# Transformer layer: normalised attention followed by a ternary feed-forward block with residuals

A Trainium2 kernel in raw Bass, and a series of changes to it. Each change is traced through the code, then its result is given.

The kernel runs 17 pipeline steps, 0 to 16, on four of its five engine streams: steps 0 to 7 begin attention for the eight groups and step 8 finishes it, steps 8 to 15 begin the feed-forward part, and step 16 finishes it. `run_steps` traces most steps singly and puts steps 2 to 5 and 9 to 12 into `Fori` loops whose two-step bodies are traced once with a register `i`. The sync engine loads each group into one of the two `xs` slots. The vector engine computes statistics into `mv`, `nmean` and `var2`, Pool takes the powers and writes the normalised tile `xn`, and the tensor engine transposes it for the projections. The scalar engine makes most of the fp16 high parts, the exponentials and the GELU. Counting semaphores such as `norm_stats`, `xn_ready`, `t_done`, `xhi_ready` and `xlo_ready` order every hand-over between engines.

## The inputs

The reference program's inputs, by name, type and shape:

~~~text
L0_attn_x: float32 [8, 512, 128]
L0_attn_W: float32 [384, 128]
L0_attn_b: float32 [384]
L0_ffn_w_up: float32 [512, 128]
L0_ffn_w_down: float32 [128, 512]
~~~

## The kernel

This version passes the check below.

~~~python
from contextlib import ExitStack
import concourse.bass as bass
from concourse import mybir
P = 128
F32 = mybir.dt.float32
F16 = mybir.dt.float16
ALU = mybir.AluOpType
ACT = mybir.ActivationFunctionType
AX = mybir.AxisListType
LN_EPS = 1e-5
RMS_EPS = 1e-8
S_N = 2.0**12
S_W = 2.0**12
S_M = 2.0**8
S_P = 2.0**12
S_V = 2.0**8
S_H = 2.0**8
LN_S_P = 8.317766166719343
def build(nc, x_d, w_d, bcol_d, bv_d, wup_d, wdn_d, out_d):
    GROUPS, TOKENS, D = x_d.shape
    F = wup_d.shape[1]
    TILES = TOKENS // P
    FC = F // P
    P_SPLIT = TILES - 1
    H_SPLIT = FC - 1
    assert D == P and w_d.shape == (P, 3, D) and FC == 4 and TILES == 4 and GROUPS == 8
    x_v = x_d.rearrange("g (p t) d -> g p (t d)", t=TILES)
    out_v = out_d.rearrange("g (p t) d -> g p (t d)", t=TILES)
    with ExitStack() as ctx:
        def sb(name, shape, dt=F32):
            return ctx.enter_context(nc.sbuf_tensor(name, shape, dt))
        def psum(name, shape, dt=F32):
            return ctx.enter_context(nc.psum_tensor(name, shape, dt))
        def sem(name):
            return ctx.enter_context(nc.semaphore(name))
        x = sb("x", [P, GROUPS, TILES * D])
        w_nat = sb("w_nat", [P, 3, D])
        b_col = sb("b_col", [P, 3])
        b_v = sb("b_v", [P, D])
        bk_sel = sb("bk_sel", [P, P])
        ffn_w = sb("ffn_w", [P, 2, F])
        part = sb("part", [P, P])
        b_abs = sb("b_abs", [P, 3])
        mcol = sb("mcol", [P, 1])
        diag = sb("diag", [P, 4])
        tot = sb("tot", [P, 3])
        wsum = sb("wsum", [P, 2])
        rcp = sb("rcp", [P, 4])
        akq = sb("akq", [P, 1])
        scl = sb("scl", [P, 8])
        ident = sb("ident", [P, P])
        ones = sb("ones", [P, P])
        big = sb("big", [P, TOKENS], F16)
        m_hi = sb("m_hi", [P, P], F16)
        m_lo = sb("m_lo", [P, P], F16)
        wv_hi = sb("wv_hi", [P, P], F16)
        wv_lo = sb("wv_lo", [P, P], F16)
        c_hi = sb("c_hi", [P, P], F16)
        c_lo = sb("c_lo", [P, P], F16)
        c_mix = sb("c_mix", [P, P], F16)
        bv_hi = sb("bv_hi", [P, P], F16)
        bv_lo = sb("bv_lo", [P, P], F16)
        bv_mix = sb("bv_mix", [P, P], F16)
        t_gt = sb("t_gt", [P, 2, F], F16)
        t_lt = sb("t_lt", [P, 2, F], F16)
        tern = sb("tern", [P, 2, F], F16)
        tern32 = sb("tern32", [P, D])
        xs = sb("xs", [P, 2, TILES * D])
        bn = sb("bn", [P, 2, TILES, 6])
        mv = sb("mv", [P, 2, TILES, 2])
        nmean = sb("nmean", [P, 2, TILES])
        var2 = sb("var2", [P, 2, 2, TILES])
        root = sb("root", [P, 2, 2, TILES])
        den = sb("den", [P, 2, TILES])
        rstd = sb("rstd", [P, 2, TILES])
        p_half = sb("p_half", [P, 2, TILES])
        m_half = sb("m_half", [P, TILES])
        xn = sb("xn", [P, 2, TILES * D])
        xT_hi = sb("xT_hi", [P, 2, TOKENS], F16)
        xT_lo = sb("xT_lo", [P, 2, TOKENS], F16)
        kq_hi = sb("kq_hi", [P, TOKENS], F16)
        kq_lo = sb("kq_lo", [P, TOKENS], F16)
        nmax = sb("nmax", [P, TILES])
        nbias = sb("nbias", [P, TILES])
        prob = sb("prob", [P, P_SPLIT, TOKENS])
        prob32 = sb("prob32", [P, 2, TOKENS])
        p_hi = sb("p_hi", [P, 2, P_SPLIT, TOKENS], F16)
        p_lo = sb("p_lo", [P, 2, P_SPLIT, TOKENS], F16)
        psums = sb("psums", [P, TILES])
        rsums = sb("rsums", [P, TILES])
        v_s = sb("v_s", [P, 2, TILES, D])
        v_hi = sb("v_hi", [P, 2, P_SPLIT, D], F16)
        v_lo = sb("v_lo", [P, 2, P_SPLIT, D], F16)
        h = sb("h", [P, H_SPLIT, TOKENS])
        h32 = sb("h32", [P, 2, TOKENS])
        h_hi = sb("h_hi", [P, 2, H_SPLIT, TOKENS], F16)
        h_lo = sb("h_lo", [P, 2, H_SPLIT, TOKENS], F16)
        sq = sb("sq", [P, FC, TOKENS])
        sqs = sb("sqs", [P, 2, TOKENS])
        meansq = sb("meansq", [P, TILES])
        rms = sb("rms", [P, TILES])
        rmsd = sb("rmsd", [P, TILES])
        rrms = sb("rrms", [P, TILES])
        psT = psum("psT", [P, TOKENS])
        psV = psum("psV", [P, TILES, D])
        psS = [psum(f"psS{i}", [P, TOKENS]) for i in range(4)]
        psO = psum("psO", [P, TILES, D])
        psQ = psum("psQ", [P, TOKENS])
        psW = psQ
        w_loaded = sem("w_loaded")
        bcol_loaded = sem("bcol_loaded")
        bv_loaded = sem("bv_loaded")
        up_loaded = sem("up_loaded")
        dn_loaded = sem("dn_loaded")
        x_loaded = sem("x_loaded")
        xs_loaded = [sem("xs_loaded_even"), sem("xs_loaded_odd")]
        consts_ready = sem("consts_ready")
        ident_ready = sem("ident_ready")
        prep = sem("prep")
        pe_prep = sem("pe_prep")
        act_prep = sem("act_prep")
        rcp_ready = sem("rcp_ready")
        wsum_ready = sem("wsum_ready")
        wsum_total = sem("wsum_total")
        tern_step = sem("tern_step")
        bn_done = sem("bn_done")
        stats_ready = sem("stats_ready")
        pool_a = sem("pool_a")
        pool_b = sem("pool_b")
        norm_stats = sem("norm_stats")
        root_ready = sem("root_ready")
        den_ready = sem("den_ready")
        rstd_ready = sem("rstd_ready")
        xn_ready = sem("xn_ready")
        t_done = sem("t_done")
        xhi_ready = sem("xhi_ready")
        xlo_ready = sem("xlo_ready")
        k_done = sem("k_done")
        kqhi_ready = sem("kqhi_ready")
        kqlo_ready = sem("kqlo_ready")
        v_done = sem("v_done")
        scores_done = sem("scores_done")
        max_done = sem("max_done")
        bias_ready = sem("bias_ready")
        exp_done = sem("exp_done")
        phi_ready = sem("phi_ready")
        plo_ready = sem("plo_ready")
        rsum_ready = sem("rsum_ready")
        vs_ready = sem("vs_ready")
        vhi_ready = sem("vhi_ready")
        vlo_ready = sem("vlo_ready")
        pv_done = sem("pv_done")
        x2_ready = sem("x2_ready")
        up_done = sem("up_done")
        gelu_done = sem("gelu_done")
        hhi_act = sem("hhi_act")
        hhi_dve = sem("hhi_dve")
        hlo_ready = sem("hlo_ready")
        sq_ready = sem("sq_ready")
        sqs_ready = sem("sqs_ready")
        q_done = sem("q_done")
        meansq_ready = sem("meansq_ready")
        rms_ready = sem("rms_ready")
        rrms_ready = sem("rrms_ready")
        down_done = sem("down_done")
        x3_ready = sem("x3_ready")
        stored = sem("stored")
        pool_gate = sem("pool_gate")
        dve_gate = sem("dve_gate")
        sp_gate = sem("sp_gate")
        EXP_SCALE, OUT_SCALE, M_SCALE, V_SCALE, T_UP, T_DN, NT_UP, NT_DN = range(8)
        A_END, B_END = GROUPS, 2 * GROUPS
        LOOPS = ((2, 6), (GROUPS + 1, GROUPS + 5))
        def after_first(g, i):
            return g >= 1 or not isinstance(i, int)
        def run_steps(eng, step):
            s = 0
            while s <= B_END:
                loop = [b for a, b in LOOPS if a == s]
                if loop:
                    with eng.Fori(0, loop[0] - s - 1, 2) as i:
                        step(s, i)
                        step(s + 1, i)
                    s = loop[0]
                else:
                    step(s, 0)
                    s += 1
        FFN_POOL = "nr01"
        HI_ON_ACT = (0, 2)
        def h_chunk(s, c):
            return h[:, c, :] if c < H_SPLIT else h32[:, s % 2, :]
        block = ctx.enter_context(nc.Block())
        @block.sync
        def _(sp):
            sp.dma_start(xs[:, 0, :], x_v[0]).then_inc(xs_loaded[0], 16)
            sp.dma_start(w_nat[:, :, :], w_d).then_inc(w_loaded, 16)
            sp.dma_start(xs[:, 1, :], x_v[1]).then_inc(xs_loaded[1], 16)
            sp.wait_ge(dn_loaded, 16)
            sp.wait_ge(xs_loaded[1], 16)
            sp.dma_start(x[:, :, :], x_d.rearrange("g (p t) d -> p g (t d)", t=TILES)).then_inc(x_loaded, 16)
            with sp.Fori(2, GROUPS - 1, 2) as i:
                for u in range(2):
                    sp.wait_ge(xn_ready, i + u - 1)
                    sp.sem_inc(sp_gate, 1)
                    sp.dma_start(xs[:, u, :], x_v[bass.ds(i + u, 1)].rearrange("g p n -> p (g n)")
                                 ).then_inc(xs_loaded[u], 16)
            with sp.Fori(0, GROUPS - 1, 2) as i:
                for u in range(2):
                    sp.wait_ge(xn_ready, i + u + GROUPS - 1)
                    sp.sem_inc(sp_gate, 1)
                    sp.wait_ge(x2_ready, i + u + 1)
                    sp.sem_inc(sp_gate, 1)
                    sp.dma_start(xs[:, u, :], x[:, bass.ds(i + u, 1), :].rearrange("p g n -> p (g n)")
                                 ).then_inc(xs_loaded[u], 16)
            with sp.Fori(0, GROUPS, 1) as i:
                sp.wait_ge(x3_ready, i + 2)
                sp.dma_start(out_v[bass.ds(i, 1)].rearrange("g p n -> p g n"),
                             x[:, bass.ds(i, 1), :]).then_inc(stored, 16)
            sp.wait_ge(stored, 16 * GROUPS)
        @block.scalar
        def _(act):
            act.dma_start(b_col[:, :], bcol_d).then_inc(bcol_loaded, 16)
            act.wait_ge(consts_ready, 1)
            for row in (0, 64):
                act.dma_start(b_v[row:row + 1, :], bv_d).then_inc(bv_loaded, 16)
            act.dma_start(ffn_w[:, 0, :], wup_d).then_inc(up_loaded, 16)
            act.dma_start(ffn_w[:, 1, :], wdn_d).then_inc(dn_loaded, 16)
            act.wait_ge(prep, 8)
            nc.scalar.activation(m_hi[:, :], psS[0][:, 0:P], ACT.Identity,
                                 scale=scl[:, M_SCALE:M_SCALE + 1])
            nc.scalar.activation(c_hi[:, :], psS[0][:, P:2 * P], ACT.Identity,
                                 scale=scl[:, M_SCALE:M_SCALE + 1]).then_inc(act_prep, 1)
            def value_heads():
                act.wait_ge(bv_loaded, 32)
                nc.scalar.activation(bv_hi[:, :], b_v[:, :], ACT.Identity,
                                     scale=scl[:, V_SCALE:V_SCALE + 1])
                nc.scalar.activation(wv_hi[:, :], w_nat[:, 2, :], ACT.Identity,
                                     scale=scl[:, V_SCALE:V_SCALE + 1]).then_inc(act_prep, 1)
            def x_head(n, i):
                act.wait_ge(t_done, n + 1 + i)
                nc.scalar.copy(xT_hi[:, n % 2, :], psT[:, :]).then_inc(xhi_ready, 1)
            def kq_head(n, i):
                act.wait_ge(k_done, n + 1 + i)
                nc.scalar.mul(kq_hi[:, :], psT[:, :], 1.0 / (S_N * S_M)).then_inc(kqhi_ready, 1)
            def exp(s, i, j):
                act.wait_ge(bias_ready, 2 * (s + i) + j // 2 + 1)
                if s >= 1 and j < P_SPLIT:
                    act.wait_ge(plo_ready, P_SPLIT * (s - 1 + i) + j + 1)
                    if j == 0:
                        act.wait_ge(rsum_ready, s + i)
                out = prob[:, j, :] if j < P_SPLIT else prob32[:, s % 2, :]
                nc.scalar.activation(out, psS[j][:, :], ACT.Exp, bias=nbias[:, j:j + 1],
                                     scale=scl[:, EXP_SCALE:EXP_SCALE + 1],
                                     accum_out=psums[:, j:j + 1]).then_inc(exp_done, 1)
            def p_head(s, i, j):
                act.wait_ge(exp_done, 4 * (s + i) + j + 1)
                nc.scalar.copy(p_hi[:, s % 2, j, :], prob[:, j, :]).then_inc(phi_ready, 1)
            def v_head(s, i):
                act.wait_ge(vs_ready, s + 1 + i)
                nc.scalar.copy(v_hi[:, s % 2, :, :], v_s[:, s % 2, 0:P_SPLIT, :]).then_inc(vhi_ready, 1)
            def gelu(s, i, c):
                g = s - GROUPS
                act.wait_ge(up_done, 4 * (g + i) + c + 1)
                if g >= 1 and c < H_SPLIT:
                    act.wait_ge(hlo_ready, H_SPLIT * (g - 1 + i) + c + 1)
                nc.scalar.activation(h_chunk(s, c), psS[c][:, :], ACT.Gelu, scale=1.0 / S_N).then_inc(gelu_done, 1)
            def h_head_and_square(s, i, c):
                g = s - GROUPS
                act.wait_ge(gelu_done, 4 * (g + i) + c + 1)
                if c in HI_ON_ACT:
                    nc.scalar.mul(h_hi[:, s % 2, c, :], h[:, c, :], S_H).then_inc(hhi_act, 1)
                if g >= 1 and c % 2 == 0:
                    act.wait_ge(sqs_ready, 2 * (g - 1 + i) + c // 2 + 1)
                nc.scalar.square(sq[:, c, :], h_chunk(s, c)).then_inc(sq_ready, 1)
            def step(s, i):
                if s == 0:
                    x_head(0, 0)
                    value_heads()
                    kq_head(0, 0)
                if s + 1 < B_END:
                    x_head(s + 1, i)
                if s < A_END:
                    exp(s, i, 0)
                    exp(s, i, 1)
                    if s + 1 < A_END:
                        kq_head(s + 1, i)
                    p_head(s, i, 0)
                    exp(s, i, 2)
                    p_head(s, i, 1)
                    exp(s, i, 3)
                    p_head(s, i, 2)
                    v_head(s, i)
                elif s < B_END:
                    gelu(s, i, 0)
                    for c in range(1, FC):
                        gelu(s, i, c)
                        h_head_and_square(s, i, c - 1)
                    h_head_and_square(s, i, FC - 1)
            run_steps(act, step)
        @block.gpsimd
        def _(pool):
            nc.gpsimd.memset(b_v[:, :], 0.0).then_inc(consts_ready, 1)
            nc.gpsimd.memset(p_half[:, :, :], 0.5)
            nc.gpsimd.memset(m_half[:, :], -0.5).then_inc(pool_b, 1)
            nc.gpsimd.memset(ident[:, :], 0.0).then_inc(pool_a, 1)
            pool.wait_ge(pool_a, 1)
            nc.gpsimd.affine_select(out=ident[:, :], in_=ident[:, :], compare_op=ALU.not_equal, fill=1.0,
                                    base=0, pattern=[[-1, P]], channel_multiplier=1).then_inc(ident_ready, 1)
            pool.wait_ge(pool_b, 1)
            def roots(n, i):
                u = n % 2
                pool.wait_ge(norm_stats, n + 1 + i)
                if n < GROUPS:
                    nc.gpsimd.tensor_tensor(rstd[:, u, :], var2[:, u, 1, :], m_half[:, :],
                                            ALU.pow).then_inc(pool_b, 1)
                else:
                    nc.gpsimd.tensor_tensor(root[:, u, :, :], var2[:, u, :, :], p_half[:, :, :],
                                            ALU.pow).then_inc(root_ready, 1)
            def apply_norm(n, i):
                u = n % 2
                if n >= 2:
                    pool.wait_ge(t_done, n - 1 + i)
                if n >= GROUPS:
                    pool.wait_ge(rstd_ready, n - GROUPS + 1 + i)
                else:
                    pool.wait_ge(pool_b, n + 2 + i)
                pool.sem_inc(pool_gate, 1)
                for t in range(TILES):
                    last = nc.gpsimd.tensor_scalar(xn[:, u, t * D:(t + 1) * D], xs[:, u, t * D:(t + 1) * D],
                                                   nmean[:, u, t:t + 1], rstd[:, u, t:t + 1], ALU.add, ALU.mult)
                last.then_inc(xn_ready, 1)
            def p_rest(s, i, j):
                pool.wait_ge(phi_ready, P_SPLIT * (s + i) + j + 1)
                nc.gpsimd.tensor_tensor(p_lo[:, s % 2, j, :], prob[:, j, :], p_hi[:, s % 2, j, :],
                                        ALU.subtract).then_inc(plo_ready, 1)
            def add_squares(s, i, k):
                g = s - GROUPS
                pool.wait_ge(sq_ready, 4 * (g + i) + 2 * k + 2)
                if g >= 1 and k == 0:
                    pool.wait_ge(q_done, g + i)
                nc.gpsimd.tensor_tensor(sqs[:, k, :], sq[:, 2 * k, :], sq[:, 2 * k + 1, :],
                                        ALU.add).then_inc(sqs_ready, 1)
            def root_meansq(s, i):
                g = s - GROUPS
                pool.wait_ge(meansq_ready, g + 2 + i)
                nc.gpsimd.tensor_tensor(rms[:, :], meansq[:, :], p_half[:, 0, :], ALU.pow).then_inc(rms_ready, 1)
            def step(s, i):
                if s == 0:
                    for n in range(2):
                        roots(n, 0)
                        apply_norm(n, 0)
                if s + 2 < B_END:
                    roots(s + 2, i)
                if s + 2 < A_END:
                    apply_norm(s + 2, i)
                if s < A_END:
                    p_rest(s, i, 0)
                    if s + 2 >= A_END:
                        apply_norm(s + 2, i)
                    p_rest(s, i, 1)
                    p_rest(s, i, 2)
                elif s < B_END:
                    for what in FFN_POOL:
                        if what == "r" and s > A_END:
                            root_meansq(s - 1, i)
                        if what == "n" and s + 2 < B_END:
                            apply_norm(s + 2, i)
                        if what in "01":
                            add_squares(s, i, int(what))
                else:
                    root_meansq(s - 1, i)
            run_steps(pool, step)
        @block.vector
        def _(dve):
            def x_at(n, i):
                slot = n % GROUPS
                if isinstance(i, int):
                    return x[:, slot + i, :]
                return x[:, bass.ds(slot + i, 1), :].rearrange("p a n -> p (a n)")
            def token_stats(n, i):
                u = n % 2
                dve.wait_ge(xs_loaded[u], 16 * (n // 2) + 16 + 8 * i)
                for t in range(TILES):
                    last = nc.vector.bn_stats(bn[:, u, t, :], xs[:, u, t * D:(t + 1) * D])
                last.then_inc(bn_done, 1)
            def combine_stats(n, i):
                u = n % 2
                if n >= 2:
                    dve.wait_ge(xn_ready, n - 1 + i)
                dve.wait_ge(bn_done, n + 1 + i)
                dve.sem_inc(dve_gate, 1)
                for t in range(TILES):
                    last = nc.vector.bn_aggr(mv[:, u, t, :], bn[:, u, t, :])
                last.then_inc(stats_ready, 1)
            def norm_inputs(n, i):
                u = n % 2
                dve.wait_ge(stats_ready, n + 1 + i)
                var = mv[:, u, :, 1]
                nc.vector.tensor_scalar(nmean[:, u, :], mv[:, u, :, 0], -1.0, None, ALU.mult)
                nc.vector.tensor_scalar(var2[:, u, 0, :], var, S_N**-2, None, ALU.mult)
                nc.vector.tensor_scalar(var2[:, u, 1, :], var, LN_EPS, S_N**-2, ALU.add,
                                        ALU.mult).then_inc(norm_stats, 1)
            def x_rest(n, i):
                dve.wait_ge(xhi_ready, n + 1 + i)
                nc.vector.scalar_tensor_tensor(out=xT_lo[:, n % 2, :], in0=psT[:, :], scalar=1.0,
                                               in1=xT_hi[:, n % 2, :], op0=ALU.mult,
                                               op1=ALU.subtract).then_inc(xlo_ready, 1)
            dve.sem_inc(meansq_ready, 1)
            dve.sem_inc(rms_ready, 1)
            dve.sem_inc(x3_ready, 1)
            nc.vector.memset(part[:, :], 0.0)
            nc.vector.memset(bk_sel[:, :], 0.0)
            nc.vector.memset(ones[:, :], 1.0)
            nc.vector.memset(c_mix[:, :], 0.0)
            nc.vector.memset(bv_mix[:, :], 0.0).then_inc(prep, 1)
            nc.vector.memset(big[:, :], S_N)
            dve.wait_ge(prep, 1)
            dve.wait_ge(bcol_loaded, 16)
            nc.vector.tensor_scalar(b_abs[:, :], b_col[:, :], -1.0, None, ALU.mult)
            nc.vector.tensor_copy(bk_sel[:, 0:1], b_col[:, 1:2])
            nc.vector.tensor_copy(bk_sel[:, 64:65], b_col[:, 1:2]).then_inc(prep, 1)
            dve.wait_ge(prep, 2)
            nc.vector.tensor_tensor(b_abs[:, :], b_abs[:, :], b_col[:, :], ALU.max)
            token_stats(0, 0)
            dve.wait_ge(w_loaded, 16)
            nc.vector.tensor_reduce(part[:, 0:3], w_nat[:, :, :], AX.X, ALU.max,
                                    apply_absolute_value=True).then_inc(prep, 1)
            combine_stats(0, 0)
            dve.wait_ge(prep, 3)
            nc.vector.tensor_tensor(part[:, 0:3], part[:, 0:3], b_abs[:, :], ALU.max).then_inc(prep, 1)
            token_stats(1, 0)
            norm_inputs(0, 0)
            dve.wait_ge(pe_prep, 1)
            nc.vector.reduce_max(mcol[:, :], psW[:, 0:P], AX.X).then_inc(prep, 1)
            combine_stats(1, 0)
            dve.wait_ge(prep, 5)
            nc.vector.tensor_scalar(diag[:, 0:3], ident[:, 0:3], mcol[:, 0:1], None, ALU.mult).then_inc(prep, 1)
            norm_inputs(1, 0)
            dve.wait_ge(pe_prep, 2)
            nc.vector.tensor_scalar(tot[:, 0:3], psW[:, P:P + 3], 1e-30, None, ALU.max).then_inc(prep, 1)
            dve.wait_ge(prep, 7)
            nc.vector.reciprocal(rcp[:, 0:3], tot[:, 0:3]).then_inc(rcp_ready, 1)
            nc.vector.tensor_scalar(scl[:, EXP_SCALE:EXP_SCALE + 1], tot[:, 0:1], tot[:, 1:2],
                                    1.0 / (D * S_N), ALU.mult, ALU.mult)
            nc.vector.tensor_scalar(scl[:, OUT_SCALE:OUT_SCALE + 1], tot[:, 2:3], 1.0 / (S_P * S_V), None,
                                    ALU.mult)
            dve.wait_ge(rcp_ready, 1)
            nc.vector.tensor_scalar(scl[:, M_SCALE:M_SCALE + 1], rcp[:, 0:1], rcp[:, 1:2], S_M, ALU.mult, ALU.mult)
            nc.vector.tensor_scalar(scl[:, V_SCALE:V_SCALE + 1], rcp[:, 2:3], S_W, None,
                                    ALU.mult).then_inc(prep, 1)
            dve.wait_ge(prep, 8)
            dve.wait_ge(act_prep, 1)
            nc.vector.scalar_tensor_tensor(out=m_lo[:, :], in0=psS[0][:, 0:P], scalar=scl[:, M_SCALE:M_SCALE + 1],
                                           in1=m_hi[:, :], op0=ALU.mult, op1=ALU.subtract)
            nc.vector.scalar_tensor_tensor(out=c_mix[64:65, :], in0=psS[0][64:65, P:2 * P],
                                           scalar=scl[64:65, M_SCALE:M_SCALE + 1],
                                           in1=c_hi[64:65, :], op0=ALU.mult, op1=ALU.subtract)
            nc.vector.tensor_copy(c_mix[0:1, :], c_hi[0:1, :]).then_inc(prep, 1)
            x_rest(0, 0)
            dve.wait_ge(act_prep, 2)
            nc.vector.scalar_tensor_tensor(out=bv_mix[64:65, :], in0=b_v[64:65, :],
                                           scalar=scl[64:65, V_SCALE:V_SCALE + 1],
                                           in1=bv_hi[64:65, :], op0=ALU.mult, op1=ALU.subtract)
            nc.vector.tensor_copy(bv_mix[0:1, :], bv_hi[0:1, :])
            nc.vector.scalar_tensor_tensor(out=wv_lo[:, :], in0=w_nat[:, 2, :],
                                           scalar=scl[:, V_SCALE:V_SCALE + 1],
                                           in1=wv_hi[:, :], op0=ALU.mult, op1=ALU.subtract).then_inc(prep, 1)
            def weight_sums():
                dve.wait_ge(up_loaded, 16)
                nc.vector.tensor_reduce(wsum[:, 0:1], ffn_w[:, 0, :], AX.X, ALU.add, apply_absolute_value=True)
                dve.wait_ge(dn_loaded, 16)
                nc.vector.tensor_reduce(wsum[:, 1:2], ffn_w[:, 1, :], AX.X,
                                        ALU.add, apply_absolute_value=True).then_inc(wsum_ready, 1)
            def ternary_weights():
                dve.wait_ge(wsum_total, 1)
                nc.vector.tensor_scalar(scl[:, T_UP:T_DN + 1], psQ[:, 0:2], 0.5 / (F * D), None, ALU.mult)
                nc.vector.tensor_scalar(scl[:, NT_UP:NT_DN + 1], psQ[:, 0:2], -0.5 / (F * D), None,
                                        ALU.mult).then_inc(tern_step, 1)
                dve.wait_ge(tern_step, 1)
                for k in range(2):
                    src = ffn_w[:, k, :]
                    nc.vector.tensor_scalar(t_gt[:, k, :], src, scl[:, T_UP + k:T_UP + k + 1], None, ALU.is_gt)
                    last = nc.vector.tensor_scalar(t_lt[:, k, :], src, scl[:, NT_UP + k:NT_UP + k + 1], None,
                                                   ALU.is_lt)
                last.then_inc(tern_step, 1)
                dve.wait_ge(tern_step, 2)
                nc.vector.tensor_tensor(tern[:, :, :], t_gt[:, :, :], t_lt[:, :, :],
                                        ALU.subtract).then_inc(tern_step, 1)
                dve.wait_ge(tern_step, 3)
                nc.vector.tensor_scalar(tern32[:, :], tern[:, 1, H_SPLIT * D:FC * D], S_H, None,
                                        ALU.mult).then_inc(tern_step, 1)
            def kq_rest(n, i):
                dve.wait_ge(kqhi_ready, n + 1 + i)
                nc.vector.scalar_tensor_tensor(out=kq_lo[:, :], in0=psT[:, :], scalar=1.0 / (S_N * S_M),
                                               in1=kq_hi[:, :], op0=ALU.mult,
                                               op1=ALU.subtract).then_inc(kqlo_ready, 1)
            def maximum(s, i, j):
                n = 4 * (s + i) + j + 1
                dve.wait_ge(scores_done, n)
                nc.vector.tensor_reduce(nmax[:, j:j + 1], psS[j][:, :], AX.X, ALU.max,
                                        negate=True).then_inc(max_done, 1)
            def exp_bias(s, i, k):
                dve.wait_ge(max_done, 4 * (s + i) + 2 * k + 2)
                nc.vector.tensor_scalar(nbias[:, 2 * k:2 * k + 2], nmax[:, 2 * k:2 * k + 2], scl[:, EXP_SCALE:EXP_SCALE + 1],
                                        LN_S_P, ALU.mult, ALU.add).then_inc(bias_ready, 1)
            def divide_values(s, i):
                dve.wait_ge(exp_done, 4 * (s + i) + 4)
                nc.vector.reciprocal(rsums[:, :], psums[:, :]).then_inc(rsum_ready, 1)
                dve.wait_ge(rsum_ready, s + 1 + i)
                dve.wait_ge(v_done, s + 1 + i)
                nc.vector.scalar_tensor_tensor(
                    out=v_s[:, s % 2, :, :], in0=psV[:, :, :], scalar=S_V * S_P / (S_N * S_W),
                    in1=rsums[:, :].unsqueeze(2).to_broadcast([P, TILES, D]),
                    op0=ALU.mult, op1=ALU.mult).then_inc(vs_ready, 1)
            def v_rest(s, i):
                dve.wait_ge(vhi_ready, s + 1 + i)
                nc.vector.tensor_tensor(v_lo[:, s % 2, :, :], v_s[:, s % 2, 0:P_SPLIT, :], v_hi[:, s % 2, :, :],
                                        ALU.subtract).then_inc(vlo_ready, 1)
            def add_attention(s, i):
                if s == 0:
                    dve.wait_ge(x_loaded, 16)
                dve.wait_ge(pv_done, s + 1 + i)
                xg = x_at(s, i)
                nc.vector.scalar_tensor_tensor(out=xg, in0=psO[:, :, :].rearrange("p t d -> p (t d)"),
                                               scalar=scl[:, OUT_SCALE:OUT_SCALE + 1], in1=xg,
                                               op0=ALU.mult, op1=ALU.add).then_inc(x2_ready, 1)
            def norm_reciprocal(n, i):
                u = n % 2
                dve.wait_ge(root_ready, n - GROUPS + 1 + i)
                nc.vector.scalar_tensor_tensor(out=den[:, u, :], in0=root[:, u, 1, :], scalar=RMS_EPS,
                                               in1=root[:, u, 0, :], op0=ALU.mult,
                                               op1=ALU.add).then_inc(den_ready, 1)
                dve.wait_ge(den_ready, n - GROUPS + 1 + i)
                nc.vector.reciprocal(rstd[:, u, :], den[:, u, :]).then_inc(rstd_ready, 1)
            def h_head(s, i, c):
                g = s - GROUPS
                dve.wait_ge(gelu_done, 4 * (g + i) + c + 1)
                nc.vector.tensor_scalar(h_hi[:, s % 2, c, :], h[:, c, :], S_H, None, ALU.mult).then_inc(hhi_dve, 1)
            def h_rest(s, i, c):
                g = s - GROUPS
                if c in HI_ON_ACT:
                    dve.wait_ge(hhi_act, len(HI_ON_ACT) * (g + i) + HI_ON_ACT.index(c) + 1)
                else:
                    dve.wait_ge(hhi_dve, (H_SPLIT - len(HI_ON_ACT)) * (g + i) + c // 2 + 1)
                nc.vector.scalar_tensor_tensor(out=h_lo[:, s % 2, c, :], in0=h[:, c, :], scalar=S_H,
                                               in1=h_hi[:, s % 2, c, :], op0=ALU.mult,
                                               op1=ALU.subtract).then_inc(hlo_ready, 1)
            def mean_square(s, i):
                g = s - GROUPS
                dve.wait_ge(q_done, g + 1 + i)
                if after_first(g, i):
                    dve.wait_ge(rms_ready, g + i + 1)
                nc.vector.tensor_scalar(meansq[:, :], psQ[:, 0:TILES], 1.0 / F, None, ALU.mult).then_inc(meansq_ready, 1)
            def rms_reciprocal(s, i):
                g = s - GROUPS
                dve.wait_ge(rms_ready, g + 2 + i)
                nc.vector.tensor_scalar(rmsd[:, :], rms[:, :], RMS_EPS, S_H, ALU.add, ALU.mult).then_inc(rrms_ready, 1)
                dve.wait_ge(rrms_ready, 2 * (g + i) + 1)
                nc.vector.reciprocal(rrms[:, :], rmsd[:, :]).then_inc(rrms_ready, 1)
            def add_ffn(s, i):
                g = s - GROUPS
                dve.wait_ge(rrms_ready, 2 * (g + i) + 2)
                dve.wait_ge(down_done, g + 1 + i)
                xg = x_at(s, i)
                for t in range(TILES):
                    last = nc.vector.scalar_tensor_tensor(
                        out=xg[:, t * D:(t + 1) * D], in0=psO[:, t, :], scalar=rrms[:, t:t + 1],
                        in1=xg[:, t * D:(t + 1) * D], op0=ALU.mult, op1=ALU.add)
                last.then_inc(x3_ready, 1)
            def step(s, i):
                if s == 0:
                    kq_rest(0, 0)
                    token_stats(2, 0)
                    combine_stats(2, 0)
                    norm_inputs(2, 0)
                if s + 1 < B_END:
                    x_rest(s + 1, i)
                if s < A_END:
                    maximum(s, i, 0)
                    maximum(s, i, 1)
                    exp_bias(s, i, 0)
                    maximum(s, i, 2)
                    maximum(s, i, 3)
                    exp_bias(s, i, 1)
                    if s + 2 >= GROUPS:
                        norm_reciprocal(s + 2, i)
                    token_stats(s + 3, i)
                    if s + 1 < A_END:
                        kq_rest(s + 1, i)
                    divide_values(s, i)
                    combine_stats(s + 3, i)
                    v_rest(s, i)
                    norm_inputs(s + 3, i)
                    if s >= 1:
                        add_attention(s - 1, i)
                    if s == 0:
                        weight_sums()
                    if s == 1:
                        ternary_weights()
                elif s < B_END:
                    if s == A_END:
                        add_attention(A_END - 1, 0)
                    if s + 3 < B_END:
                        token_stats(s + 3, i)
                    h_rest(s, i, 0)
                    if s + 3 < B_END:
                        combine_stats(s + 3, i)
                    if s > A_END:
                        mean_square(s - 1, i)
                    if s + 2 < B_END:
                        norm_reciprocal(s + 2, i)
                    h_head(s, i, 1)
                    h_rest(s, i, 1)
                    if s + 3 < B_END:
                        norm_inputs(s + 3, i)
                    if s > A_END:
                        rms_reciprocal(s - 1, i)
                    h_rest(s, i, 2)
                    if s > A_END:
                        add_ffn(s - 1, i)
                else:
                    mean_square(s - 1, i)
                    rms_reciprocal(s - 1, i)
                    add_ffn(s - 1, i)
            run_steps(dve, step)
        @block.tensor
        def _(pe):
            pe.wait_ge(prep, 4)
            pe.wait_ge(ident_ready, 1)
            nc.tensor.transpose(psW[:, 0:P], part[:, :], ident[:, :]).then_inc(pe_prep, 1)
            nc.tensor.matmul(psS[0][:, 0:P], w_nat[:, 1, :], w_nat[:, 0, :], start=True, stop=True)
            nc.tensor.matmul(psS[0][:, P:2 * P], bk_sel[:, :], w_nat[:, 0, :], start=True, stop=True)
            pe.wait_ge(prep, 6)
            nc.tensor.matmul(psW[:, P:P + 3], ones[:, :], diag[:, 0:3], start=True, stop=True).then_inc(pe_prep, 1)
            def transposes(n, i):
                pe.wait_ge(xn_ready, n + 1 + i)
                if n >= 1:
                    pe.wait_ge(xlo_ready, n + i)
                    if n <= GROUPS:
                        pe.wait_ge(kqlo_ready, n + i)
                for t in range(TILES):
                    last = nc.tensor.transpose(psT[:, t * P:(t + 1) * P], xn[:, n % 2, t * D:(t + 1) * D],
                                               ident[:, :])
                last.then_inc(t_done, 1)
            def project_keys(n, i):
                pe.wait_ge(xlo_ready, n + 1 + i)
                nc.tensor.matmul(psT[:, :], m_hi[:, :], xT_hi[:, n % 2, :], start=True, stop=False)
                nc.tensor.matmul(psT[:, :], m_hi[:, :], xT_lo[:, n % 2, :], start=False, stop=False)
                nc.tensor.matmul(psT[:, :], m_lo[:, :], xT_hi[:, n % 2, :], start=False, stop=False)
                nc.tensor.matmul(psT[:, :], c_mix[:, :], big[:, :], start=False, stop=True).then_inc(k_done, 1)
            def project_values(n, i):
                if n >= 1:
                    pe.wait_ge(vs_ready, n + i)
                for t in range(TILES):
                    hi = xT_hi[:, n % 2, t * P:(t + 1) * P]
                    lo = xT_lo[:, n % 2, t * P:(t + 1) * P]
                    nc.tensor.matmul(psV[:, t, :], hi, wv_hi[:, :], start=True, stop=False)
                    nc.tensor.matmul(psV[:, t, :], hi, wv_lo[:, :], start=False, stop=False)
                    nc.tensor.matmul(psV[:, t, :], lo, wv_hi[:, :], start=False, stop=False)
                    last = nc.tensor.matmul(psV[:, t, :], big[:, 0:P], bv_mix[:, :], start=False, stop=True)
                last.then_inc(v_done, 1)
            def scores(s, i):
                pe.wait_ge(kqlo_ready, s + 1 + i)
                for j in range(TILES):
                    if s >= 1:
                        pe.wait_ge(exp_done, 4 * (s - 1 + i) + j + 1)
                    hi = kq_hi[:, j * P:(j + 1) * P]
                    lo = kq_lo[:, j * P:(j + 1) * P]
                    nc.tensor.matmul(psS[j][:, :], hi, xT_hi[:, s % 2, :], start=True, stop=False)
                    nc.tensor.matmul(psS[j][:, :], hi, xT_lo[:, s % 2, :], start=False, stop=False)
                    nc.tensor.matmul(psS[j][:, :], lo, xT_hi[:, s % 2, :], start=False,
                                     stop=True).then_inc(scores_done, 1)
            def weigh_values(s, i):
                pe.wait_ge(vlo_ready, s + 1 + i)
                pe.wait_ge(plo_ready, P_SPLIT * (s + i + 1))
                pe.wait_ge(exp_done, TILES * (s + i + 1))
                if after_first(s, i):
                    pe.wait_ge(x2_ready, s + i)
                u = s % 2
                for t in range(TILES):
                    for j in range(P_SPLIT):
                        hi = p_hi[:, u, j, t * P:(t + 1) * P]
                        lo = p_lo[:, u, j, t * P:(t + 1) * P]
                        nc.tensor.matmul(psO[:, t, :], hi, v_hi[:, u, j, :], start=(j == 0), stop=False)
                        nc.tensor.matmul(psO[:, t, :], hi, v_lo[:, u, j, :], start=False, stop=False)
                        nc.tensor.matmul(psO[:, t, :], lo, v_hi[:, u, j, :], start=False, stop=False)
                    last = nc.tensor.matmul(psO[:, t, :], prob32[:, u, t * P:(t + 1) * P], v_s[:, u, P_SPLIT, :],
                                            start=False, stop=True)
                last.then_inc(pv_done, 1)
            def project_up(s, i):
                g = s - GROUPS
                pe.wait_ge(xlo_ready, s + 1 + i)
                for c in range(FC):
                    if g >= 1:
                        pe.wait_ge(gelu_done, 4 * (g - 1 + i) + c + 1)
                    else:
                        pe.wait_ge(exp_done, 4 * (A_END - 1) + c + 1)
                    w = tern[:, 0, c * P:(c + 1) * P]
                    nc.tensor.matmul(psS[c][:, :], w, xT_hi[:, s % 2, :], start=True, stop=False)
                    nc.tensor.matmul(psS[c][:, :], w, xT_lo[:, s % 2, :], start=False,
                                     stop=True).then_inc(up_done, 1)
            def sum_squares(s, i):
                g = s - GROUPS
                pe.wait_ge(sqs_ready, 2 * (g + i) + 2)
                if after_first(g, i):
                    pe.wait_ge(meansq_ready, g + i + 1)
                for t in range(TILES):
                    nc.tensor.matmul(psQ[:, t:t + 1], sqs[:, 0, t * P:(t + 1) * P], ones[:, 0:1],
                                     start=True, stop=False)
                    last = nc.tensor.matmul(psQ[:, t:t + 1], sqs[:, 1, t * P:(t + 1) * P], ones[:, 0:1],
                                            start=False, stop=True)
                last.then_inc(q_done, 1)
            def project_down(s, i):
                g = s - GROUPS
                pe.wait_ge(hlo_ready, H_SPLIT * (g + i + 1))
                pe.wait_ge(gelu_done, FC * (g + i + 1))
                pe.wait_ge(x2_ready, GROUPS)
                if after_first(g, i):
                    pe.wait_ge(x3_ready, g + i + 1)
                u = s % 2
                for t in range(TILES):
                    for c in range(H_SPLIT):
                        w = tern[:, 1, c * P:(c + 1) * P]
                        nc.tensor.matmul(psO[:, t, :], h_hi[:, u, c, t * P:(t + 1) * P], w,
                                         start=(c == 0), stop=False)
                        nc.tensor.matmul(psO[:, t, :], h_lo[:, u, c, t * P:(t + 1) * P], w,
                                         start=False, stop=False)
                    last = nc.tensor.matmul(psO[:, t, :], h32[:, u, t * P:(t + 1) * P], tern32[:, :],
                                            start=False, stop=True)
                last.then_inc(down_done, 1)
            def step(s, i):
                if s == 0:
                    transposes(0, 0)
                    pe.wait_ge(prep, 9)
                    project_keys(0, 0)
                if s + 1 < B_END:
                    transposes(s + 1, i)
                if s < A_END:
                    scores(s, i)
                    if s == 0:
                        pe.wait_ge(prep, 10)
                    project_values(s, i)
                    if s + 1 < A_END:
                        project_keys(s + 1, i)
                    if s >= 1:
                        weigh_values(s - 1, i)
                    if s == 0:
                        pe.wait_ge(wsum_ready, 1)
                        nc.tensor.matmul(psQ[:, 0:2], ones[:, :], wsum[:, :], start=True,
                                         stop=True).then_inc(wsum_total, 1)
                else:
                    if s == A_END:
                        weigh_values(A_END - 1, 0)
                        pe.wait_ge(tern_step, 4)
                    if s < B_END:
                        project_up(s, i)
                    if s > A_END:
                        sum_squares(s - 1, i)
                        project_down(s - 1, i)
            run_steps(pe, step)
def kernel(L0_attn_x, L0_attn_W, L0_attn_b, L0_ffn_w_up, L0_ffn_w_down):
    import numpy as np
    import concourse.bacc as bacc
    from concourse.bass_utils import run_bass_kernel_spmd
    x = np.ascontiguousarray(L0_attn_x)
    w = np.asarray(L0_attn_W).reshape(3, P, P)
    b = np.asarray(L0_attn_b).reshape(3, P)
    f = L0_ffn_w_up.shape[0]
    arrays = {
        "x": x,
        "w": np.ascontiguousarray(np.stack([w[0], w[1], w[2].T], axis=1)),
        "b_cols": np.ascontiguousarray(b.T),
        "b_v": np.ascontiguousarray(b[2:3]),
        "w_up_t": np.ascontiguousarray(np.asarray(L0_ffn_w_up).T),
        "w_down_t": np.ascontiguousarray(
            np.asarray(L0_ffn_w_down).T.reshape(f // P, P, P).transpose(1, 0, 2).reshape(P, f)),
    }
    nc = bacc.Bacc("TRN2", target_bir_lowering=False, num_devices=1)
    args = [nc.dram_tensor(f"in_{name}", a.shape, mybir.dt.from_np(a.dtype), kind="ExternalInput").ap()
            for name, a in arrays.items()]
    out = nc.dram_tensor("out", x.shape, F32, kind="ExternalOutput").ap()
    build(nc, *args, out)
    r = run_bass_kernel_spmd(nc, [{f"in_{name}": a for name, a in arrays.items()}], core_ids=[0])
    return r.results[0]["out"]
~~~

## The check

Each version is built for the chip and then run in the instruction-level simulator with its race detector on. The run must end, and the outputs must be finite and agree with the reference within bounds. A version can fail by a data race (a PSUM bank conflict among them), a semaphore race, a deadlock, NaN or inf, wrong values, a read of memory that it has not written, or a refusal by the build. The simulator fills memory that was never written with NaN and refuses most reads of bytes that still belong to an earlier tile.

## Change 1, to the kernel above

~~~diff
--- before.py
+++ after.py
@@ -311,7 +311,7 @@
                 u = n % 2
                 pool.wait_ge(norm_stats, n + 1 + i)
                 if n < GROUPS:
-                    nc.gpsimd.tensor_tensor(rstd[:, u, :], var2[:, u, 1, :], m_half[:, :],
+                    nc.gpsimd.tensor_tensor(rstd[:, u, :], var2[:, u, 0, :], m_half[:, :],
                                             ALU.pow).then_inc(pool_b, 1)
                 else:
                     nc.gpsimd.tensor_tensor(root[:, u, :, :], var2[:, u, :, :], p_half[:, :, :],
@@ -397,9 +397,12 @@
                 dve.wait_ge(stats_ready, n + 1 + i)
                 var = mv[:, u, :, 1]
                 nc.vector.tensor_scalar(nmean[:, u, :], mv[:, u, :, 0], -1.0, None, ALU.mult)
-                nc.vector.tensor_scalar(var2[:, u, 0, :], var, S_N**-2, None, ALU.mult)
-                nc.vector.tensor_scalar(var2[:, u, 1, :], var, LN_EPS, S_N**-2, ALU.add,
-                                        ALU.mult).then_inc(norm_stats, 1)
+                if n >= GROUPS:
+                    nc.vector.tensor_scalar(var2[:, u, 1, :], var, LN_EPS, S_N**-2, ALU.add, ALU.mult)
+                    nc.vector.tensor_scalar(var2[:, u, 0, :], var, S_N**-2, None, ALU.mult).then_inc(norm_stats, 1)
+                else:
+                    nc.vector.tensor_scalar(var2[:, u, 0, :], var, LN_EPS, S_N**-2, ALU.add,
+                                            ALU.mult).then_inc(norm_stats, 1)
             def x_rest(n, i):
                 dve.wait_ge(xhi_ready, n + 1 + i)
                 nc.vector.scalar_tensor_tensor(out=xT_lo[:, n % 2, :], in0=psT[:, :], scalar=1.0,
~~~

For `n < GROUPS`, `norm_inputs` now writes only the epsilon variance, into slot 0 of `var2`, and `roots` reads it there; for later `n`, both slots are written in swapped order. Two things are to be checked: whether `roots` for `n < GROUPS` reads the slot that `norm_inputs` filled, and whether both `var2` slots are written for group 8, whose `norm_inputs` is traced inside the first loop.

For `n < GROUPS`, `norm_inputs` writes `var2[:, u, 0, :]` and then raises `norm_stats`; `roots` waits for `n + 1 + i` and reads `var2[:, u, 0, :]`. Writer and reader name the same slot, so groups 0 to 7 get their epsilon variance.

Steps 2 to 5 are `Fori(0, 3, 2)` with a body traced as `step(2, i)` and `step(3, i)`. The calls there are `norm_inputs(5, i)` and `norm_inputs(6, i)`; with `i` = 0 and 2 they serve groups 5, 6, 7 and 8. The Python test `n >= GROUPS` sees 6 when group 8 is handled, so group 8 takes the `else` branch and fills only slot 0 of `u` = 0. Groups 0, 2, 4 and 6 used that branch too, so `var2[:, 0, 1, :]` has never been written.

In step 6 Pool traces `roots(8, 0)`. Its wait for `norm_stats` 9 is met by group 8's call, and it reads `var2[:, u, :, :]`, both slots. Half of that read is unwritten memory. Slot 0 also holds the epsilon variance instead of the plain one, but this same read is refused before any value counts.

Verdict: it reads memory that it has not written, or goes out of bounds.

Result: the version read memory that it had not written, or went out of bounds.

~~~text
RuntimeError: Attempt to read data for sbuf tensor var2 (id: 42) accessed memory that's partially uninitialized
~~~

## Change 2, to the kernel above

~~~diff
--- before.py
+++ after.py
@@ -397,9 +397,12 @@
                 dve.wait_ge(stats_ready, n + 1 + i)
                 var = mv[:, u, :, 1]
                 nc.vector.tensor_scalar(nmean[:, u, :], mv[:, u, :, 0], -1.0, None, ALU.mult)
-                nc.vector.tensor_scalar(var2[:, u, 0, :], var, S_N**-2, None, ALU.mult)
-                nc.vector.tensor_scalar(var2[:, u, 1, :], var, LN_EPS, S_N**-2, ALU.add,
-                                        ALU.mult).then_inc(norm_stats, 1)
+                if n >= GROUPS:
+                    nc.vector.tensor_scalar(var2[:, u, 1, :], var, LN_EPS, S_N**-2, ALU.add, ALU.mult)
+                    nc.vector.tensor_scalar(var2[:, u, 0, :], var, S_N**-2, None, ALU.mult).then_inc(norm_stats, 1)
+                else:
+                    nc.vector.tensor_scalar(var2[:, u, 0, :], var, LN_EPS, S_N**-2, ALU.add,
+                                            ALU.mult).then_inc(norm_stats, 1)
             def x_rest(n, i):
                 dve.wait_ge(xhi_ready, n + 1 + i)
                 nc.vector.scalar_tensor_tensor(out=xT_lo[:, n % 2, :], in0=psT[:, :], scalar=1.0,
~~~

The change makes `norm_inputs` write only slot 0 of `var2`, with the epsilon variance, when `n < GROUPS`, and write both slots in swapped order otherwise. Two things are to be checked: whether the slot `var2[:, u, 1, :]` that `roots` reads for `n < GROUPS` has been written, and whether `roots` finds both slots filled for group 8, whose `norm_inputs` is traced inside the first loop.

In the vector preamble `norm_inputs(0, 0)` has `n` = 0, so the new `else` branch runs: it writes `var2[:, 0, 0, :]` and raises `norm_stats` to 1. Pool's first work in step 0 is `roots(0, 0)`, which waits for `norm_stats` 1 and then reads `var2[:, u, 1, :]` with `u` = 0 as the base of `ALU.pow`. The wait orders the two instructions correctly, but the writer filled slot 0 and the reader takes slot 1. No earlier call of `norm_inputs` exists, so every byte of that operand is unwritten when Pool reads it.

The second place is faulty as well. The loop body is traced as `norm_inputs(5, i)` and `norm_inputs(6, i)`, so group 8 is served by `n` = 6 with `i` = 2 and also fills slot 0 alone, while `roots(8, 0)` reads both slots. That read belongs to step 6. The one in `roots(0, 0)` opens Pool's step 0 and is met first, on the very first read of `var2`.

Verdict: it reads memory that it has not written, or goes out of bounds.

Result: the version read memory that it had not written, or went out of bounds.

~~~text
RuntimeError: Attempt to read data for sbuf tensor var2 (id: 42) accessed memory that's uninitialized
~~~

## Change 3, to the kernel above

~~~diff
--- before.py
+++ after.py
@@ -429,13 +429,11 @@
             dve.wait_ge(prep, 3)
             nc.vector.tensor_tensor(part[:, 0:3], part[:, 0:3], b_abs[:, :], ALU.max).then_inc(prep, 1)
             token_stats(1, 0)
-            norm_inputs(0, 0)
             dve.wait_ge(pe_prep, 1)
             nc.vector.reduce_max(mcol[:, :], psW[:, 0:P], AX.X).then_inc(prep, 1)
             combine_stats(1, 0)
             dve.wait_ge(prep, 5)
             nc.vector.tensor_scalar(diag[:, 0:3], ident[:, 0:3], mcol[:, 0:1], None, ALU.mult).then_inc(prep, 1)
-            norm_inputs(1, 0)
             dve.wait_ge(pe_prep, 2)
             nc.vector.tensor_scalar(tot[:, 0:3], psW[:, P:P + 3], 1e-30, None, ALU.max).then_inc(prep, 1)
             dve.wait_ge(prep, 7)
~~~

The change removes the calls `norm_inputs(0, 0)` and `norm_inputs(1, 0)` from the vector engine's preamble. Two things are to be checked: whether `nmean` and `var2` hold the values of groups 0 and 1 when `apply_norm` and `roots` read them, and whether `norm_stats` reaches the counts that `roots(0, 0)` and `roots(1, 0)` wait for before the vector engine blocks in `x_rest(0, 0)`.

`combine_stats(0, 0)` and `combine_stats(1, 0)` still fill `mv`, but `nmean` and `var2` are written inside `norm_inputs`, whose first call is now `norm_inputs(2, 0)` in `step(0, 0)`. Both slots are therefore empty when groups 0 and 1 need them. Pool's reads stand behind `pool.wait_ge(norm_stats, n + 1 + i)`, so that wait is met before the missing data.

`norm_stats` is 0 and `roots(0, 0)` needs 1, so Pool parks before `apply_norm(0, 0)` and `xn_ready` stays 0. The tensor engine finishes its preamble and parks in `transposes(0, 0)`, which needs `xn_ready` 1; `t_done` stays 0. The scalar engine passes `prep` 8, raises `act_prep` to 1 and parks in `x_head(0, 0)`, which needs `t_done` 1; `xhi_ready` stays 0.

The vector engine reaches `prep` 9 and then `x_rest(0, 0)`, which needs `xhi_ready` 1. `norm_inputs(2, 0)` comes after that wait in its own stream, and it is what would raise `norm_stats`. Each of the four engines waits on the next, and the circle is closed.

Verdict: it deadlocks.

Result: the version deadlocked.

~~~text
DeadlockException: Deadlock detected!
simulate(): machine quiescent with 35 timeline(s) still parked — deadlock:
  core 0 I-154: parked on SemWait { wait: SyncWait { sync_type: semaphore, id: 126, ant_name: Some("t_done"), wait_mode: sem_ge_imm, wait_value: Some(1), wait_reg: None }, receive_overhead_ns: 8 }
  core 0 I-1558: parked on DeviceAcquire { device: Engine { engine: PE, component: WAIT_STAGE }, role: OTHER, parts: DeviceParts { mask: 65535, mode: 0 } }
  core 0 I-1558: parked on SemWait { wait: SyncWait { sync_type: semaphore, id: 125, ant_name: Some("xn_ready"), wait_mode: sem_ge_imm, wait_value: Some(1), wait_reg: None }, receive_overhead_ns: 29 }
  core 0 I-1559: parked on DeviceAcquire { device: Engine { engine: PE, component: WAIT_STAGE }, role: OTHER, parts: DeviceParts { mask: 65535, mode: 0 } }
[cut]
~~~

## Change 4, to the kernel above

~~~diff
--- before.py
+++ after.py
@@ -590,7 +590,6 @@
                     divide_values(s, i)
                     combine_stats(s + 3, i)
                     v_rest(s, i)
-                    norm_inputs(s + 3, i)
                     if s >= 1:
                         add_attention(s - 1, i)
                     if s == 0:
@@ -611,8 +610,6 @@
                         norm_reciprocal(s + 2, i)
                     h_head(s, i, 1)
                     h_rest(s, i, 1)
-                    if s + 3 < B_END:
-                        norm_inputs(s + 3, i)
                     if s > A_END:
                         rms_reciprocal(s - 1, i)
                     h_rest(s, i, 2)
~~~

The change removes the `norm_inputs(s + 3, i)` calls from both the attention and the FFN branches of the vector engine's `step`. Two things are to be checked: whether `norm_stats` still reaches the count that `roots(s + 2, i)` waits for at every step, and whether `nmean` and `var2` hold the statistics of group `n` when `apply_norm` and `roots` read them from slot `n % 2`.

`norm_inputs` raises `norm_stats` by 1 per call, and three calls remain: `norm_inputs(0, 0)`, `norm_inputs(1, 0)` and `norm_inputs(2, 0)`. The count ends at 3. Pool's step 0 runs `roots(0, 0)`, `roots(1, 0)` and `roots(2, 0)`, which need 1, 2 and 3. Step 1 opens with `roots(3, 0)`, which needs 4, so Pool parks with `xn_ready` at 3.

The others follow in step 2, at `i` = 0. The tensor engine's `transposes(3, i)` needs `xn_ready` 4, so `t_done` stays 3. The scalar engine's `x_head(3, i)` needs `t_done` 4, so `xhi_ready` stays 3. The vector engine's `x_rest(3, i)` needs `xhi_ready` 4. The sync engine, at `i` = 4 and `u` = 1 of its refill loop, waits for `xn_ready` 4. All five streams are parked.

As for the contents, slot 3 % 2 = 1 of `nmean` and `var2` still holds group 1's values, which would be stale for group 3. Pool's wait for 4 stands in front of both reads, so the stop is met first.

Verdict: it deadlocks.

Result: the version deadlocked.

~~~text
DeadlockException: Deadlock detected!
simulate(): machine quiescent with 8 timeline(s) still parked — deadlock:
  The program has branches, so an instruction said to be still to come may never run.
  Core 0: PL is stuck at I-608 (TensorTensor, kernel.py:314): norm_stats (Sem121) is 3 and must be >= 4. Everything found on this core that adds to it has run; DVE I-924 (TensorScalarPtr, kernel.py:401) is the last in program order.
  Core 0: PE is stuck at I-1682 (RegisterAlu, just before kernel.py:639): xn_ready (Sem125) is 3 and must be >= 4. PL I-615 (TensorScalarPtr, kernel.py:329) would add 1, but comes 5 instructions after I-608, where PL is stuck; 8 more instructions would add to it.
[cut]
~~~
